# A change to a kernel

A Trainium2 kernel in raw Bass. Each change is traced through the code before it is run; then its result is given, and at the end why.

## The inputs

From the reference program:

~~~python
kernel_name = 'mk_cond_seq_d2_seqx_r8_4e9589'
~~~

The reference program's inputs, by name, type and shape:

~~~text
x: float32 [16, 128, 144]
cond_1152: float32 [16, 144]
L0_cond_w_adaln: float32 [144, 864]
L0_cond_b_adaln: float32 [864]
L0_cond_w_qkv: float32 [144, 432]
L0_cond_b_qkv: float32 [432]
L0_cond_w_proj: float32 [144, 144]
L0_cond_b_proj: float32 [144]
L0_cond_w_gate: float32 [144, 4]
L0_cond_w1: float32 [4, 144, 576]
L0_cond_b1: float32 [4, 576]
L0_cond_w2: float32 [4, 576, 144]
L0_cond_b2: float32 [4, 144]
L1_cond_ln1_w: float32 [144]
L1_cond_ln1_b: float32 [144]
L1_cond_wq: float32 [144, 144]
L1_cond_wk: float32 [144, 144]
L1_cond_wv: float32 [144, 144]
L1_cond_wo: float32 [144, 144]
L1_cond_wo_b: float32 [144]
L1_cond_ln2_w: float32 [144]
L1_cond_ln2_b: float32 [144]
L1_cond_fc1_w: float32 [144, 576]
L1_cond_fc1_b: float32 [576]
L1_cond_fc2_w: float32 [576, 144]
L1_cond_fc2_b: float32 [144]
L1_cond_ada_w: float32 [144, 864]
L1_cond_ada_b: float32 [864]
~~~

## The kernel

This version passes the check below. Parts that the changes do not touch are left out, as marked.

~~~python
from contextlib import ExitStack
import concourse.bass as bass
from concourse import mybir
ALU = mybir.AluOpType
ACT = mybir.ActivationFunctionType
AX = mybir.AxisListType
F32 = mybir.dt.float32
F32R = mybir.dt.float32r
BF16 = mybir.dt.bfloat16
P = 128
BATCH, SEQ, C = 16, 128, 144
HEADS, HD = 16, 9
EXPERTS, HID = 4, 576
SCALE = HD ** -0.5
EPS = (1e-6, 1e-5)
CM = P
CR = C - CM
SLOT = 32
NS = P // SLOT
G = 4
NG = BATCH // G
# ... lines 22 to 28 stand in the diff
MROWS = SROWS + 2
CT = HD * HEADS
ROWS8 = 8 * HEADS
VW = 32
MT0 = EXPERTS * HID // P
MT1 = 5
MSET = (0, 1, 3, 4)
def build(nc, x, cond, w_adaln, b_adaln, w_qkv, b_qkv, w_proj, b_proj, w_gate, w1, b1, w2, b2,
          ln1_w, ln1_b, wq, wk, wv, wo, wo_b, ln2_w, ln2_b, fc1_w, fc1_b, fc2_w, fc2_b,
          ada_w, ada_b, out):
    qk_dram = nc.dram_tensor("qk_scratch", [G, 2, PARTS, CT, SEQ], BF16).ap()
    gate_dram = nc.dram_tensor("gate_scratch", [2, 2, BATCH, C], F32).ap()
    with ExitStack() as ctx:
        def sb(name, shape, dt=F32):
            return ctx.enter_context(nc.sbuf_tensor(name, shape, dt))
# ... lines 44 to 51 stand in the diff
        stats = sb("stats", [P, G, 6])
        msum, mdif, sq2, mean, vdif, vown = [sb(n, [P, G]) for n in
# ... lines 54 to 57 left out
        xn = sb("xn", [P, G, CM])
        xr = sb("xr", [P, G, NS, SLOT])
# ... lines 60 to 69 left out
        lnm = sb("lnm", [P, 4])
        lnr = sb("lnr", [P, 4])
        c_nat = sb("c_nat", [BATCH, C + 1])
        c_tmp = sb("c_tmp", [BATCH, 3 * C])
        cT = sb("cT", [P, BATCH])
        cTr = sb("cTr", [CR + 1, BATCH])
        gates = sb("gates", [BATCH, 2, 2 * C])
# ... lines 77 to 83 left out
        wqk_hi = [sb(f"wqk_hi{l}", [P, 2 * C], F32R) for l in range(2)]
        wqk_lo = [sb(f"wqk_lo{l}", [P, 2 * C], F32R) for l in range(2)]
        wqk_r = [sb(f"wqk_r{l}", [P, 2 * C], F32R) for l in range(2)]
        wv_r = [sb(f"wv_r{l}", [P, C], F32R) for l in range(2)]
        wo_m = [sb(f"wo_m{l}", [P, C]) for l in range(2)]
        wo_r = [sb(f"wo_r{l}", [CR + 1, C]) for l in range(2)]
# ... lines 90 to 101 left out
        w2_sb = sb("w2_sb", [P, EXPERTS * MT1, C])
# ... lines 103 to 105 left out
        hid4 = sb("hid4", [P, GT])
        NA = 6 * C
        ada_m = [hid[:, (2 * l) * NA:(2 * l + 1) * NA] for l in range(2)]
        ada_r = [hid[0:CR + 1, (2 * l + 1) * NA:(2 * l + 2) * NA] for l in range(2)]
        o = 4 * NA
        s1 = hid[:, o:o + N0]
        s1r = hid[:, o + N0:o + 2 * N0]
        o += 2 * N0
        sf = hid[:, o:o + N1]
        sfr = hid[:, o + N1:o + 2 * N1]
        parts = sb("parts", [P, 3, PARTS, GT], BF16)
        resid = sb("resid", [P, GT])
        QA = sb("QA", [P, G, HEADS, SEQ], BF16)
        KA = sb("KA", [P, G, HEADS, SEQ], BF16)
        V = sb("V", [P, G, HEADS, VW])
# ... lines 121 to 156 left out
        def need(eng, name, value):
            if isinstance(value, int) and value <= 0:
                return
            eng.wait_ge(s[name], value)
        def xt(t):
            return xs[:, bass.ds(t * C, C)] if not isinstance(t, int) else xs[:, t * C:(t + 1) * C]
        def col(tile, ph, t):
            return tile[:, ph, t:t + 1] if isinstance(t, int) else tile[:, ph, bass.ds(t, 1)]
        def following(ph, g):
# ... lines 166 to 172 stand in the diff
                own = k < G
                if pos + LEAD < QUADS * G or (own and not last):
                    yield "MAX", pos + LEAD
                if own:
                    yield "SCORE", pos
                if not last and pos in (3, 4, 5):
                    yield "QK_PARTS", pos - 3
                if not last and pos in (5, 8, 12):
                    yield "LOAD", (1, (5, 8, 12).index(pos))
                if pos - 1 < QUADS * G and not (first and pos == 0):
                    yield "PV", pos - 1
                if q == 2 and (k + 1 < G or (own and not last)):
# ... lines 185 to 192 stand in the diff
                if pos == 0:
                    yield "V3", 0
# ... lines 195 to 214 stand in the diff
                    yield "QK", t
                    yield "QK_PARTS", t
                for j in range(G):
                    yield "LOAD", (0, j)
# ... lines 219 to 235 stand in the diff
                    yield "LOGITS", 0
                if not (first and m < 4):
                    yield "UP", m
                if L == 0 and m == 6:
                    yield "LOGITS_T", 0
                if L == 0 and m == 10:
                    yield "MIX", 0
# ... lines 243 to 257 left out
        def phases(eng, setup, attention, mlp):
            def group(order, stage, L, g):
                for what, i in order:
                    if what == "MLP":
                        mlp(*i, L, 0)
                    elif what == "START":
                        attention(*i, L + 1, 0, True)
                    else:
                        stage(what, i, L, g)
            setup()
# ... lines 268 to 274 stand in the diff
                group(mlp_order(L, True, False), mlp, L, 0)
                with eng.Fori(1, NG - 1) as g:
                    group(mlp_order(L, False, False), mlp, L, g)
                group(mlp_order(L, False, True), mlp, L, NG - 1)
        def after(ph, g):
            return (ph + 1, 0) if isinstance(g, int) and g == NG - 1 else (ph, g + 1)
        def inputs_used(eng, ph, g):
            if isinstance(g, int) and g == 0:
# ... lines 283 to 287 left out
        def rows(t):
            return P if t < 2 else 2 * HEADS
# ... lines 290 to 296 left out
        def _(sp):
# ... lines 298 to 301 left out
            def load_ada(L, w, b):
                done = s[f"ld_ada{L}"]
                sp.dma_start(ada_m[L], w[0:CM, :]).then_inc(done, 16)
                sp.dma_start(ada_r[L][0:CR, :], w[CM:C, :]).then_inc(done, 16)
                sp.dma_start(ada_r[L][CR:CR + 1, :], b.unsqueeze(0)).then_inc(done, 16)
            load_ada(0, w_adaln, b_adaln)
            sp.dma_start(sq[0][:, :], w_qkv[0:CM, :]).then_inc(s["ld_qkv0"], 16)
            need(sp, "zeroed", 1)
            for k in range(NS):
# ... lines 311 to 329 stand in the diff
                        sp.dma_start(sqr[1][SLOT * k:SLOT * k + CR, i * C:(i + 1) * C],
                                     w[CM:C, :]).then_inc(s["ld_qkv1"], 16)
                e = w1.rearrange("e c h -> c e h")
# ... lines 333 to 340 stand in the diff
                    sp.dma_start(s1r[a:a + CR, :].rearrange("p (e h) -> p e h", e=EXPERTS),
                                 e[CM:C]).then_inc(s["ld_w1"], 16)
                    sp.dma_start(s1r[a + CR:a + CR + 1, :], b1f).then_inc(s["ld_w1"], 16)
                    sp.dma_start(sgr[a:a + CR, :], w_gate[CM:C, :]).then_inc(s["ld_w1"], 16)
                    sp.dma_start(sfr[a:a + CR, :], fc1_w[CM:C, :]).then_inc(s["ld_f1"], 16)
                    sp.dma_start(sfr[a + CR:a + CR + 1, :], fc1_b.unsqueeze(0)).then_inc(s["ld_f1"], 16)
                half = P // 2
                for e in range(EXPERTS):
                    m, odd = MT1 * e, e % 2
                    sp.dma_start(w2_sb[:, m + odd:m + odd + 4, :],
                                 w2[e, odd * half:odd * half + 4 * P, :].rearrange("(m p) c -> p m c", p=P)
                                 ).then_inc(s["ld_w2"], 16)
                    if odd:
                        sp.dma_start(w2_sb[half:P, m, :], w2[e, 0:half, :]).then_inc(s["ld_w2"], 16)
                    else:
                        sp.dma_start(w2_sb[0:half, m + 4, :], w2[e, 4 * P:HID, :]).then_inc(s["ld_w2"], 16)
                sp.dma_start(b2_sb[:, :, :], b2.partition_broadcast(P)).then_inc(s["ld_w2"], 16)
                sp.dma_start(f2_sb[:, 0:4, :],
                             fc2_w[0:4 * P, :].rearrange("(m p) c -> p m c", p=P)).then_inc(s["ld_w2"], 16)
                sp.dma_start(f2_sb[0:HID - 4 * P, 4, :], fc2_w[4 * P:HID, :]).then_inc(s["ld_w2"], 16)
                sp.dma_start(f2_sb[HID - 4 * P:HID - 4 * P + 1, 4, :],
                             fc2_b.unsqueeze(0)).then_inc(s["ld_w2"], 16)
# ... lines 363 to 375 left out
            def load_qk(a, j):
# ... lines 377 to 385 left out
                for p in range(PARTS):
                    r = p * PARTS * HD
                    sp.dma_start(KA[r:r + PARTS * HD, j, :, :].rearrange("p h t -> p (h t)"),
                                 qk_dram[j, 1, p].rearrange("(d h) t -> d (h t)", h=HEADS)
                                 .partition_broadcast(PARTS)).then_inc(qk_ld[j], 16)
            def load_gate(L, which, g, dst, name, done, count):
                need(sp, done, count)
# ... lines 393 to 411 stand in the diff
                if what == "LOAD":
                    load_qk(a + i[0], i[1])
            def mlp(what, i, L, g):
                m = NG * L + g
                if what == "GATE_LOAD":
                    load_gate(L, 1, g, g_mlp, "g_mlp_ld", "x_mlp", G * m)
                if what == "DOWN" and i == G - 1 and L == 1:
                    need(sp, "x_mlp", G * m + G)
                    t = G * g
                    ov = out.rearrange("b p c -> p b c")
                    dst = ov[:, t:t + G, :] if isinstance(g, int) else ov[:, bass.ds(t, G), :]
# ... lines 423 to 429 stand in the diff
            gp = nc.gpsimd
            gp.memset(ident[:, :], 0.0)
            gp.memset(identb[:, :], 0.0)
            gp.memset(xr[:, :, :, :], 0.0)
            gp.memset(minus_half[:, :], -0.5)
            gp.memset(lnr[:, 0:1], 1.0)
            gp.memset(lnr[:, 1:2], 0.0)
            gp.memset(lnr[:, 2:3], 1.0)
            gp.memset(lnr[:, 3:4], 0.0).then_inc(s["pooled"], 1)
            pool.wait_ge(s["pooled"], 1)
            for m in (ident, identb):
                gp.affine_select(out=m[:, :], in_=m[:, :], compare_op=ALU.not_equal, fill=1.0, base=0,
                                 pattern=[[-1, P]], channel_multiplier=1)
            gp.memset(xr[:, :, :, CR:CR + 1], 1.0).then_inc(s["pooled"], 1)
            gp.memset(V[:, :, :, :], 0.0).then_inc(s["pooled"], 1)
            pool.wait_ge(s["pooled"], 3)
# ... lines 446 to 451 stand in the diff
                                 ALU.subtract).then_inc(s["split_s"], 1)
                pool.wait_ge(s["split_s"], 3 * n + 1)
                for i in range(2):
                    a = SLOT * (2 * i + 1)
                    gp.tensor_tensor(rest[a:a + SLOT, :], srcr[a:a + SLOT, :],
                                     rest[a:a + SLOT, :].bitcast(F32),
                                     ALU.subtract).then_inc(s["split_s"], 1)
                    pool.wait_ge(s["split_s"], 3 * n + 2 + i)
            def inverse_deviation(ph, g):
                n = NG * ph + g
                need(pool, "aggr_s", n + 1)
                gp.tensor_tensor(rstd[:, :], var_eps[:, :], minus_half[:, :],
                                 ALU.pow).then_inc(s["rstd_s"], 1)
# ... lines 465 to 469 left out
            def attention(what, i, L, g, start=False):
# ... lines 471 to 483 left out
            def mlp(what, i, L, g):
# ... lines 485 to 490 left out
                for j in range(G):
# ... lines 492 to 494 left out
                    wcol = cw[:, j, :].unsqueeze(2).to_broadcast([P, EXPERTS, C])
                    need(pool, "b2_s", 3 * t - 1)
                    gp.tensor_tensor(bw[:, :, :], b2_sb[:, :, :], wcol, ALU.mult).then_inc(s["b2_s"], 1)
                    need(pool, "b2_s", 3 * t + 1)
                    gp.tensor_tensor(bw2[:, :, :], bw[:, 0:2, :], bw[:, 2:4, :],
                                     ALU.add).then_inc(s["b2_s"], 1)
                    need(pool, "b2_s", 3 * t + 2)
# ... lines 502 to 508 stand in the diff
            def h_main(ph, g):
                n = NG * ph + g
                inputs_used(act, ph, g)
                if isinstance(n, int) and n == 0:
                    act.wait_ge(s["mod_read"], 1)
                need(act, "T_done", 2 * n + 1)
                for j in range(G):
                    t = G * g + j
                    last = sc.activation(h32[:, j * SEQ:(j + 1) * SEQ], PREP[:, j * SEQ:(j + 1) * SEQ],
                                         ACT.Identity, bias=col(b_main, ph, t), scale=col(a_main, ph, t))
                last.then_inc(s["h_main"], 1)
            def h_round(ph, g, rest):
                n = NG * ph + g
                if rest:
                    need(act, "h_rest", n + 1)
                    sc.copy(hR[:, :], r32[:, :]).then_inc(s["r_hi"], 1)
# ... lines 525 to 536 stand in the diff
                sc.copy(parts[0:n, t, 1, :], resid[0:n, :]).then_inc(s["part_b"], 1)
            def v_out(a, k):
                need(act, "v_mm", 2 * a + k + 1)
                if isinstance(a, int) and a == 0 and k == 0:
                    act.wait_ge(s["pooled"], 4)
                if k == 0:
                    need(act, "pv_mm", 16 * (a - 1) + 12)
                    sc.copy(V[:, 0:G - 1, :, 0:HD].rearrange("p j h d -> p (j h) d"),
                            PREP[:, 0:(G - 1) * C].rearrange("p (h d) -> p h d", d=HD)
                            ).then_inc(s["v_ready"], 1)
                else:
                    need(act, "v3_ready", a)
                    sc.copy(v_last[:, :], PREP[:, 0:C]).then_inc(s["v_ready"], 1)
# ... lines 550 to 554 left out
            def m_out(B, j):
                need(act, "mt_mm", B + 1)
                need(act, "m_ld", 16 * B)
                sc.copy(mT[:, :], SMALL[0:2 * HEADS, 0:SEQ // 2].bitcast(BF16)).then_inc(s["mt_c"], 1)
# ... lines 559 to 565 left out
            def o_out(B, j):
                need(act, "pv_mm", 4 * B + 4)
                need(act, "o_T", B)
                sc.copy(osb[:, :], bank[O_BANK[j % 2]][:, :]).then_inc(s["o_ev"], 1)
            def a_out(B, o_bank):
                need(act, "a_T", B + 1)
                need(act, "proj_mm", B)
                sc.copy(aT[:, :], o_bank[:, 0:SEQ])
                sc.copy(aTr[:, :], o_bank[0:CR + 1, SEQ:2 * SEQ]).then_inc(s["a_c"], 1)
            def gates_out(L):
# ... lines 576 to 589 stand in the diff
                if what == "SCORE":
                    exp_quad(16 * a + i, i % 2)
# ... lines 592 to 595 left out
                if what == "ATT_T":
                    a_out(G * a + i, bank[O_BANK[i % 2]])
                if what == "V":
# ... lines 599 to 601 left out
                if what == "H_MAIN":
                    h_main(*after(2 * L, g))
# ... lines 604 to 613 stand in the diff
                        act.wait_ge(s["ld_w1"], 16 * (2 + 3 * NS))
                        sc.copy(w1_hi[:, :], s1)
                        sc.copy(w1_r[:, :], s1r).then_inc(s["wsplit"], 1)
                    if g == NG - 1 and what == "GATE_LOAD":
                        act.wait_ge(s["ld_f1"], 16 * (1 + 2 * NS))
                        for dst, src in ((wg_hi[:, :], sg[:, :]), (wg_r[:, :], sgr[:, :]),
                                         (f1_hi[:, :], sf), (f1_r[:, :], sfr)):
                            last = sc.copy(dst, src)
                        last.then_inc(s["wsplit"], 1)
            def mlp(what, i, L, g):
                if what == "LOGITS":
                    need(act, "gl_mm", g + 1)
                    need(act, "lg_T", g)
                    sc.copy(lgT[:, :], SMALL[0:EXPERTS, :]).then_inc(s["gl_c"], 1)
# ... lines 628 to 635 left out
                if what == "UP" and L == 1:
# ... lines 637 to 641 left out
                    dst = hid[:, i * GT:(i + 1) * GT] if i < 4 else hid4[0:n, :]
                    sc.activation(dst, bank[i % 4][0:n, :], ACT.Gelu).then_inc(s["f1_gelu"], 1)
                if what == "MIX":
                    need(act, "gate_e", g + 1)
                    sc.activation(ex[:, :, :], dl[:, :, :], ACT.Exp).then_inc(s["gate_x"], 1)
                if what == "H_MAIN":
                    h_main(*after(2 * L + 1, g))
                if what in ("H_REST", "H_SPLIT"):
                    h_round(*after(2 * L + 1, g), what == "H_SPLIT")
            def start():
                setup()
# ... lines 653 to 658 stand in the diff
            v = nc.vector
            done = [0]
# ... lines 661 to 664 left out
            def weights(L):
                dve.wait_ge(s["ld_qkv%d" % L], NQKV[L])
                for src, dst in ((sq[L], wp32), (sqr[L], wr32)):
                    sv = src[:, 0:2 * C].rearrange("p (w h d) -> p w d h", w=2, d=HD)
                    for w in range(2):
                        v.tensor_copy(dst[:, w * ROWS8:(w + 1) * ROWS8].rearrange("p (d h) -> p d h", d=8),
                                      sv[:, w, 0:8, :])
                    last = v.tensor_copy(dst[:, 2 * ROWS8:2 * C].rearrange("p (w h) -> p w h", w=2),
                                         sv[:, :, 8, :])
                step(last)
                v.tensor_copy(wqk_hi[L][:, :], wp32[:, :])
                v.tensor_copy(wqk_r[L][:, :], wr32[:, :])
                step(v.tensor_copy(wv_r[L][:, :], sqr[L][:, 2 * C:3 * C]))
                v.tensor_tensor(wqk_lo[L][:, :], wp32[:, :], wqk_hi[L][:, :].bitcast(F32), ALU.subtract)
                for k in (1, 3):
                    a, b = SLOT * k, SLOT * (k + 1)
                    v.tensor_tensor(wqk_r[L][a:b, :], wr32[a:b, :], wqk_r[L][a:b, :].bitcast(F32),
                                    ALU.subtract)
                    last = v.tensor_tensor(wv_r[L][a:b, :], sqr[L][a:b, 2 * C:3 * C],
                                           wv_r[L][a:b, :].bitcast(F32), ALU.subtract)
                last.then_inc(s["qk_weights"], 1)
                dve.wait_ge(s["qk_weights"], L + 1)
            def modulation(L):
# ... lines 688 to 694 stand in the diff
                    shr, sclr = bk[:, 64 + 32 * i:80 + 32 * i], bk[:, 80 + 32 * i:96 + 32 * i]
                    v.tensor_scalar(a_main[:, ph, :], scl, 1.0, None, ALU.add)
                    v.tensor_copy(b_main[:, ph, :], sh)
                    v.tensor_scalar(a_rest[:, ph, :], sclr, mask[:, 0:1], mask[:, 1:2], ALU.mult, ALU.add)
                    step(v.tensor_scalar(b_rest[:, ph, :], shr, mask[:, 0:1], None, ALU.mult))
                    if L == 1:
                        for a, b, ln in ((a_main, b_main, lnm), (a_rest, b_rest, lnr)):
                            step(v.scalar_tensor_tensor(b[:, ph, :], a[:, ph, :], ln[:, 2 * i + 1:2 * i + 2],
                                                        b[:, ph, :], ALU.mult, ALU.add))
                            step(v.tensor_scalar(a[:, ph, :], a[:, ph, :], ln[:, 2 * i:2 * i + 1], None,
                                                 ALU.mult))
                v.tensor_copy(c_tmp[:, 0:1], c_tmp[:, C:C + 1]).then_inc(s["mod_read"], 1)
            def norm(ph, g):
# ... lines 708 to 728 left out
                v.scalar_tensor_tensor(vdif[:, :], mdif[:, :], 0.25, mdif[:, :], ALU.mult, ALU.mult)
                v.tensor_scalar(vown[:, :], sq2[:, :], 1.0 / C, EPS[ph // 2], ALU.mult,
# ... lines 731 to 736 stand in the diff
                    dve.wait_ge(s["pooled"], 2)
                for j in range(G):
                    x_ = xt(G * g + j)
                    v.tensor_scalar(xn[:, j, :], x_[:, 0:CM], mean[:, j:j + 1], rstd[:, j:j + 1],
                                    ALU.subtract, ALU.mult)
                    last = v.tensor_scalar(xr[:, j, :, 0:CR],
                                           x_[:, CM:C].unsqueeze(1).to_broadcast([P, NS, CR]),
                                           mean[:, j:j + 1], rstd[:, j:j + 1], ALU.subtract, ALU.mult)
                last.then_inc(s["normed"], 1)
            def h_rest(ph, g):
# ... lines 747 to 749 left out
                for j in range(G):
                    t = G * g + j
                    last = v.tensor_scalar(r32[:, j * SEQ:(j + 1) * SEQ], PREP[:, j * SEQ:(j + 1) * SEQ],
                                           col(a_rest, ph, t), col(b_rest, ph, t), ALU.mult, ALU.add)
                last.then_inc(s["h_rest"], 1)
            def h_split(ph, g):
                n = NG * ph + g
                need(dve, "h_hi", n + 1)
                v.tensor_tensor(hlo[:, :], h32[:, :], hhi[:, :].bitcast(F32), ALU.subtract)
                need(dve, "r_hi", n + 1)
# ... lines 760 to 770 stand in the diff
                if q == 0:
                    need(dve, "msplit", 2 * B)
                v.tensor_reduce(mx[:, HQ * q:HQ * (q + 1)],
                                bank[S_BANK[q % 2]][:, :].rearrange("p (h k) -> p h k", k=SEQ),
# ... lines 775 to 799 left out
            def gating(g):
# ... lines 801 to 803 left out
                v.tensor_copy(lg[:, :, :].rearrange("p j e -> p (j e)"),
                              SMALL[:, 0:G * EXPERTS]).then_inc(s["gate_s"], 1)
# ... lines 806 to 835 left out
            def experts_residual(g, j, pair):
# ... lines 837 to 842 left out
                for e in (2 * pair, 2 * pair + 1):
# ... lines 844 to 846 left out
                    src = bank[O_BANK[e // 2]][:, (e % 2) * C:(e % 2 + 1) * C]
# ... lines 848 to 867 left out
            def setup():
                v.memset(sqr[0][:, :], 0.0)
                v.memset(sqr[1][:, :], 0.0).then_inc(s["zeroed"], 1)
                v.memset(c_nat[:, C:C + 1], 1.0)
                step(v.memset(mask[:, :], 0.0))
# ... lines 873 to 892 stand in the diff
                a = NG * L + g
# ... lines 894 to 912 stand in the diff
                    attention_residual(a + i // G, G * g + i, B + i, i % G, bank[O_BANK[i % 2]])
# ... lines 914 to 919 stand in the diff
                    h_split(*after(2 * L + 1, g))
# ... lines 921 to 931 left out
        def _(pe):
            te = nc.tensor
            def transposes(ph, g, rest):
# ... lines 935 to 940 left out
                for j in range(G):
                    src = xr[:, j, :, :].rearrange("p s c -> p (s c)") if rest else xn[:, j, :]
                    last = te.transpose(PREP[:, j * SEQ:(j + 1) * SEQ], src, ident[:, :])
                last.then_inc(s["T_done"], 1)
            def product(dst, hi, lo, rest, cols):
                te.matmul(dst, lo[:, cols], hhi[:, :], start=True, stop=False)
# ... lines 947 to 959 stand in the diff
                else:
                    need(pe, "v_ready", 2 * a + 1)
                for c, j in enumerate(((0, 1, 2), (3,))[k]):
                    dst, tok = PREP[:, c * C:(c + 1) * C], slice(j * SEQ, (j + 1) * SEQ)
                    te.matmul(dst, h32[:, tok], sq[L][:, 2 * C:3 * C], start=True, stop=False)
                    last = te.matmul(dst, hR[:, tok], wv_r[L][:, :], start=False, stop=True)
# ... lines 966 to 1006 left out
            def att_T(B, o_bank):
                need(pe, "an_s", B + 1)
                te.transpose(o_bank[:, 0:SEQ], an[:, 0:CM], ident[:, :])
                te.transpose(o_bank[0:CR + 1, SEQ:2 * SEQ], an[:, CM:C + 1], ident[:, :]).then_inc(s["a_T"], 1)
            def project(L, B, o_bank):
                need(pe, "a_c", B + 1)
# ... lines 1013 to 1045 stand in the diff
                if L == 1 and start and what == "MAX" and i == 0:
                    need(pe, "gelu", MT0 * NG)
                    need(pe, "gate_s", 4 * NG)
# ... lines 1049 to 1058 stand in the diff
                    need(pe, "v_ready", 2 * a + 2)
                    transposes(*after(2 * L, g), False)
                if what == "H_REST":
# ... lines 1062 to 1074 stand in the diff
                    scores_T(B + i // QUADS, i // QUADS % G, i % QUADS)
                if what == "PV":
                    weigh(a + i // (QUADS * G), B + i // QUADS, i // QUADS % G, i % QUADS)
                if what == "OUT_T":
                    out_T(B + i, bank[O_BANK[i % 2]])
# ... lines 1080 to 1097 left out
            def down_experts(g, j, pair):
# ... lines 1099 to 1103 left out
                for e in (2 * pair, 2 * pair + 1):
                    dst = bank[O_BANK[pair]][:, (e % 2) * C:(e % 2 + 1) * C]
# ... lines 1106 to 1110 left out
            def down(g, j):
# ... lines 1112 to 1115 left out
                dst = bank[O_BANK[j % 2]][:, 0:C]
                for m in range(MT1):
                    n = P if m < 4 else HID - 4 * P + 1
                    src = hid[:, m * GT + j * SEQ:m * GT + (j + 1) * SEQ] if m < 4 \
# ... lines 1120 to 1122 left out
            def mlp(what, i, L, g):
# ... lines 1124 to 1173 left out
~~~

## The check

Each version is built for the chip and then run in the instruction-level simulator with its race detector on. The run must end, and the outputs must be finite and agree with the reference within bounds. A version can fail by a data race, a semaphore race, a deadlock, NaN or inf, wrong values, a read of memory that it has not written, or a refusal by the build. The simulator fills memory that was never written with NaN and refuses most reads of bytes that still belong to an earlier tile. The race detector takes semaphore waits and drains, with what follows from them, as order. Queue order serves between TensorE's matmuls and transposes, except in the row-tile case below; on another engine it does not order a compute instruction's write after an earlier compute instruction's read, whatever the distance. It also counts as data races, when nothing orders them, two engines on one PSUM bank and 32-partition quadrant, reads included; two matmuls from different row tiles of one tiling mode into one bank and quadrant; and two Pool instructions in which different Q7 cores both read or both write the same 16 partitions, the cores being counted from each operand's start partition. A wait on an engine's compute instruction covers its earlier compute instructions. Most reads of SBUF or PSUM bytes last written under another tensor's name are refused, padding included.

## Change 1, to the kernel above

~~~diff
--- before.py
+++ after.py
@@ -22,7 +22,7 @@
 GT = G * SEQ
 QUADS = 4
 HQ = HEADS // QUADS
-AHEAD = 2
+AHEAD = 3
 LEAD = 6
 PARTS = 3
 SROWS = PARTS * PARTS * HD
@@ -44,8 +44,10 @@
         def sem(name):
             return ctx.enter_context(nc.semaphore(name))
         bank = [ctx.enter_context(nc.psum_tensor(f"bank{i}", [P, 512], F32)) for i in range(8)]
-        MOD_BANK = (0, 3)
         S_BANK, ST_BANK, O_BANK, PREP, SMALL = (0, 1), (2, 3), (4, 5), bank[6], bank[7]
+        MOD_BANK = (bank[0][:, 0:P], SMALL[:, P // 2:P // 2 + P])
+        GATE_BANK = (bank[4][:, 0:2 * C], SMALL[:, 3 * P // 2:3 * P // 2 + 2 * C])
+        START_BANK = (PREP, bank[1], bank[2])
         xs = sb("xs", [P, BATCH * C])
         ident = sb("ident", [P, P])
         identb = sb("identb", [P, P], BF16)
@@ -166,7 +168,7 @@
             if isinstance(g, int) and g == NG - 1:
                 return (ph + 1, 0) if ph < 3 else None
             return ph, g + 1
-        def attention_order(first, last):
+        def attention_order(first, last, mod_too=False):
             tail = mlp_prefix(last)
             for pos in range(0 if first else -AHEAD, QUADS * (G + 1) if last else QUADS * G - AHEAD):
                 k, q = pos // QUADS, pos % QUADS
@@ -185,8 +187,11 @@
                     yield "MAX_T", k + 1
                 if not (first and k < 1) and q > 0:
                     yield ("OUT_T", "ATT_T", "PROJ")[q - 1], k - 1
+                if pos == -3:
+                    yield "V", (0, 1)
+                    yield "NORM", 1
                 if pos == -2:
-                    yield "NORM", 1
+                    yield "NORM_APPLY", 1
                 if pos == -1:
                     yield "LOAD", (0, 3)
                     yield "H_MAIN", 1
@@ -195,20 +200,23 @@
                     yield "H_REST", 1
                 if pos == 1:
                     yield "H_SPLIT", 1
-                if pos == 5:
+                if pos == 3:
                     yield "GATE_LOAD", 0
                 if not last and pos in (2, 3, 4):
                     yield "QK", pos - 2
-                if not last and pos in (12, 13):
-                    yield "V", (1, pos - 12)
+                if not last and pos == 12:
+                    yield "V", (1, 0)
+                if mod_too and 7 <= pos < 7 + MOD_STEPS:
+                    yield "MOD", pos - 7
                 if not own:
                     yield from tail[q]
+        MOD_STEPS = 5
         def mlp_prefix(last):
             if not last:
                 return None
             return [[("MLP", s_) for s_ in part] for part in
-                    (OVERLAP[0:3], OVERLAP[3:4], OVERLAP[4:5], OVERLAP[5:])]
-        OVERLAP = [("GATE_LOAD", 0), ("NORM", 1), ("UP", 0), ("UP", 1), ("UP", 2), ("UP", 3)]
+                    (OVERLAP[0:4], OVERLAP[4:5], OVERLAP[5:6], OVERLAP[6:])]
+        OVERLAP = [("GATE_LOAD", 0), ("NORM", 1), ("NORM_APPLY", 1), ("UP", 0), ("UP", 1), ("UP", 2), ("UP", 3)]
         def attention_start(L):
             if L == 0:
                 for t in range(3):
@@ -219,17 +227,20 @@
                 yield "V", (0, 0)
                 yield "V", (0, 1)
             yield "NORM", 1
+            yield "NORM_APPLY", 1
             for p in range(LEAD):
                 yield "MAX", p
                 if p == 2:
                     yield "H_MAIN", 1
                 if p == 3:
                     yield "MAX_T", 0
+            yield "STARTED", 0
         def mlp_order(L, first, last):
             if not first:
                 yield "GATE_LOAD", 0
                 if not (last and L == 1):
                     yield "NORM", 1
+                    yield "NORM_APPLY", 1
             tiles = MT0 if L == 0 else MT1
             for m in range(tiles):
                 if L == 0 and m == 4:
@@ -268,7 +279,7 @@
             for L in range(2):
                 for what, i in attention_start(L):
                     attention(what, i, L, 0, True)
-                group(attention_order(True, False), attention, L, 0)
+                group(attention_order(True, False, mod_too=L == 0), attention, L, 0)
                 with eng.Fori(1, NG - 1) as g:
                     group(attention_order(False, False), attention, L, g)
                 group(attention_order(False, True), attention, L, NG - 1)
@@ -311,19 +322,19 @@
                 sp.dma_start(sqr[0][SLOT * k:SLOT * k + CR, :], w_qkv[CM:C, :]).then_inc(s["ld_qkv0"], 16)
                 sp.dma_start(sqr[0][SLOT * k + CR:SLOT * k + CR + 1, :],
                              b_qkv.unsqueeze(0)).then_inc(s["ld_qkv0"], 16)
-            load_ada(1, ada_w, ada_b)
-            need(sp, "pooled", 1)
-            for i, v in enumerate((ln1_w, ln1_b, ln2_w, ln2_b)):
-                sp.dma_start(lnm[:, i:i + 1], v[0:CM].unsqueeze(1)).then_inc(s["ld_ln"], 16)
-                for k in range(NS):
-                    sp.dma_start(lnr[SLOT * k:SLOT * k + CR, i:i + 1],
-                                 v[CM:C].unsqueeze(1)).then_inc(s["ld_ln"], 16)
             sp.dma_start(xd[:, G:], xv[:, G:]).then_inc(s["ld_x"], 16)
-            for L, (w, b) in enumerate(((w_proj, b_proj), (wo, wo_b))):
-                sp.dma_start(wo_m[L][:, :], w[0:CM, :]).then_inc(s["ld_wo"], 16)
-                sp.dma_start(wo_r[L][0:CR, :], w[CM:C, :]).then_inc(s["ld_wo"], 16)
-                sp.dma_start(wo_r[L][CR:CR + 1, :], b.unsqueeze(0)).then_inc(s["ld_wo"], 16)
             def load_late():
+                for L, (w, b) in enumerate(((w_proj, b_proj), (wo, wo_b))):
+                    sp.dma_start(wo_m[L][:, :], w[0:CM, :]).then_inc(s["ld_wo"], 16)
+                    sp.dma_start(wo_r[L][0:CR, :], w[CM:C, :]).then_inc(s["ld_wo"], 16)
+                    sp.dma_start(wo_r[L][CR:CR + 1, :], b.unsqueeze(0)).then_inc(s["ld_wo"], 16)
+                load_ada(1, ada_w, ada_b)
+                need(sp, "pooled", 1)
+                for i, v in enumerate((ln1_w, ln1_b, ln2_w, ln2_b)):
+                    sp.dma_start(lnm[:, i:i + 1], v[0:CM].unsqueeze(1)).then_inc(s["ld_ln"], 16)
+                    for k in range(NS):
+                        sp.dma_start(lnr[SLOT * k:SLOT * k + CR, i:i + 1],
+                                     v[CM:C].unsqueeze(1)).then_inc(s["ld_ln"], 16)
                 for i, w in enumerate((wq, wk, wv)):
                     sp.dma_start(sq[1][:, i * C:(i + 1) * C], w[0:CM, :]).then_inc(s["ld_qkv1"], 16)
                     for k in range(NS):
@@ -333,8 +344,7 @@
                 sp.dma_start(s1.rearrange("p (e h) -> p e h", e=EXPERTS), e[0:CM]).then_inc(s["ld_w1"], 16)
                 sp.dma_start(sg[:, :], w_gate[0:CM, :]).then_inc(s["ld_w1"], 16)
                 sp.dma_start(sf, fc1_w[0:CM, :]).then_inc(s["ld_f1"], 16)
-                need(sp, "zeroed", 2)
-                need(sp, "pooled", 4)
+                need(sp, "pooled", 5)
                 b1f = b1.rearrange("e h -> (e h)").unsqueeze(0)
                 for k in range(NS):
                     a = SLOT * k
@@ -393,19 +403,20 @@
                 src = gate_dram[L, which, bass.ds(G * g, G), :] if not isinstance(g, int) \
                     else gate_dram[L, which, G * g:G * (g + 1), :]
                 sp.dma_start(dst[:, :, :], src.partition_broadcast(P)).then_inc(s[name], 16)
-            def setup():
-                load_late()
+            def store_gates(L):
+                need(sp, "gate_c", 2 * L + 2)
+                sp.dma_start(gate_dram[L].rearrange("w b c -> b w c"),
+                             gates[:, L, :].rearrange("b (w c) -> b w c", w=2)).then_inc(s["gate_st"], 16)
+                need(sp, "gate_st", 16 * (L + 1))
             def attention(what, i, L, g, start=False):
                 a = NG * L + g
                 if what == "GATE_LOAD":
                     load_gate(L, 0, g, g_att, "g_att_ld", "x_att", G * a)
-                if start and what == "MAX" and i == LEAD - 1 and L == 0:
-                    for l in range(2):
-                        need(sp, "gate_c", 2 * l + 2)
-                        sp.dma_start(gate_dram[l].rearrange("w b c -> b w c"),
-                                     gates[:, l, :].rearrange("b (w c) -> b w c", w=2)
-                                     ).then_inc(s["gate_st"], 16)
-                    need(sp, "gate_st", 32)
+                if L == 0 and what == "STARTED":
+                    store_gates(0)
+                    load_late()
+                if what == "MOD" and i == MOD_STEPS - 1:
+                    store_gates(1)
                 nxt = a if start else a + 1
                 if what == "QK_PARTS":
                     store_parts(nxt, i)
@@ -423,7 +434,7 @@
                     src = xs[:, t * C:(t + G) * C] if isinstance(g, int) \
                         else xs[:, bass.ds(t * C, G * C)]
                     sp.dma_start(dst, src.rearrange("p (b c) -> p b c", c=C)).then_inc(s["st_out"], 16)
-            phases(sp, setup, attention, mlp)
+            phases(sp, lambda: None, attention, mlp)
             sp.wait_ge(s["st_out"], 16 * NG)
         @block.gpsimd
         def _(pool):
@@ -446,6 +457,10 @@
             gp.memset(V[:, :, :, HD:HD + 1], 1.0)
             gp.memset(sgr[:, :], 0.0)
             gp.memset(beat[:, :, :, :], 0.0)
+            gp.memset(s1r, 0.0)
+            gp.memset(sfr, 0.0)
+            gp.memset(w2_sb[:, MT1 - 1:MT1 + 1, :], 0.0)
+            gp.memset(w2_sb[:, 3 * MT1 - 1:3 * MT1 + 1, :], 0.0)
             gp.memset(an[:, C:C + 1], 1.0).then_inc(s["pooled"], 1)
             def split(n, hi, lo, rest, src, srcr):
                 gp.tensor_tensor(lo[:, :], src, hi[:, :].bitcast(F32),
@@ -502,7 +517,13 @@
                     need(pool, "acc_s", 4 * (t - 2) + 1)
                     gp.tensor_tensor(bias2[:, j % 2, :], bw2[:, 0, :], bw2[:, 1, :],
                                      ALU.add).then_inc(s["b2_s"], 1)
-            phases(pool, lambda: inverse_deviation(0, 0), attention, mlp)
+            def setup():
+                inverse_deviation(0, 0)
+                pool.wait_ge(s["pooled"], 4)
+                pool.wait_ge(s["rstd_s"], 1)
+                gp.memset(KA[64:96, :, :, :], -1.0).then_inc(s["pooled"], 1)
+                pool.wait_ge(s["pooled"], 5)
+            phases(pool, setup, attention, mlp)
         @block.scalar
         def _(act):
             sc = nc.scalar
@@ -525,12 +546,12 @@
                 else:
                     need(act, "h_main", n + 1)
                     sc.copy(hhi[:, :], h32[:, :]).then_inc(s["h_hi"], 1)
-            def part_a(a, t):
+            def part_a(a, t, src):
                 n = P if t < 2 else 2 * HEADS
                 if t == 0:
                     need(act, "scr_w", 192 * a)
                 need(act, "qk_mm", 3 * a + t + 1)
-                sc.copy(parts[0:n, t, 0, :], PREP[0:n, :]).then_inc(s["part_a"], 1)
+                sc.copy(parts[0:n, t, 0, :], src[0:n, :]).then_inc(s["part_a"], 1)
             def part_b(a, t):
                 n = P if t < 2 else 2 * HEADS
                 need(act, "part_r", 3 * a + t + 1)
@@ -576,14 +597,13 @@
                 act.wait_ge(s["mod_mm"], 3 * L + 3)
                 for w in range(2):
                     sc.copy(gates[:, L, w * C:(w + 1) * C],
-                            bank[O_BANK[L]][0:BATCH, w * C:(w + 1) * C]).then_inc(s["gate_c"], 1)
+                            GATE_BANK[L][0:BATCH, w * C:(w + 1) * C]).then_inc(s["gate_c"], 1)
             def setup():
                 act.wait_ge(s["ld_c"], 16)
                 sc.activation(c_tmp[:, C:2 * C], c_nat[:, 0:C], ACT.Exp, scale=-1.0).then_inc(s["silu"], 1)
                 act.wait_ge(s["cond_T"], 1)
                 sc.copy(cT[:, :], SMALL[:, 0:BATCH])
                 sc.copy(cTr[:, :], SMALL[0:CR + 1, BATCH:2 * BATCH]).then_inc(s["cond_c"], 1)
-                gates_out(0)
             def attention(what, i, L, g, start=False):
                 a = NG * L + g
                 nxt = a if start else a + 1
@@ -604,10 +624,10 @@
                 if what in ("H_REST", "H_SPLIT"):
                     h_round(*after(2 * L, g), what == "H_SPLIT")
                 if what == "QK":
-                    part_a(nxt, i)
+                    part_a(nxt, i, START_BANK[i] if start else PREP)
                 if what == "QK_PARTS":
                     part_b(nxt, i)
-                if start and what == "MAX" and i == LEAD - 1 and L == 0:
+                if what == "MOD" and i == MOD_STEPS - 1:
                     gates_out(1)
                 if L == 0 and not start and isinstance(g, int):
                     if g == 0 and what == "QK_PARTS" and i == 2:
@@ -653,6 +673,7 @@
                 h_main(0, 0)
                 h_round(0, 0, False)
                 h_round(0, 0, True)
+                gates_out(0)
             phases(act, start, attention, mlp)
         @block.vector
         def _(dve):
@@ -688,7 +709,7 @@
                 dve.wait_ge(s["mod_mm"], 3 * L + 1)
                 if L == 1:
                     dve.wait_ge(s["ld_ln"], NLN)
-                bk = bank[MOD_BANK[L]]
+                bk = MOD_BANK[L]
                 for i in range(2):
                     ph = 2 * L + i
                     sh, scl = bk[:, 32 * i:32 * i + 16], bk[:, 32 * i + 16:32 * i + 32]
@@ -731,6 +752,8 @@
                                 ALU.add).then_inc(s["vars_s"], 1)
                 need(dve, "vars_s", n + 1)
                 v.tensor_tensor(var_eps[:, :], vdif[:, :], vown[:, :], ALU.add).then_inc(s["aggr_s"], 1)
+            def norm_apply(ph, g):
+                n = NG * ph + g
                 need(dve, "rstd_s", n + 1)
                 need(dve, "T_done", 2 * n)
                 if isinstance(n, int) and n == 0:
@@ -760,11 +783,11 @@
                 half = slice(2 * SLOT, P)
                 v.tensor_tensor(hR[half, :], r32[half, :], hR[half, :].bitcast(F32),
                                 ALU.subtract).then_inc(s["h_ready"], 1)
-            def part_r(a, t):
+            def part_r(a, t, src):
                 n = P if t < 2 else 2 * HEADS
                 need(dve, "part_a", 3 * a + t + 1)
                 need(dve, "part_c", 3 * a + t)
-                v.tensor_tensor(resid[0:n, :], PREP[0:n, :], parts[0:n, t, 0, :],
+                v.tensor_tensor(resid[0:n, :], src[0:n, :], parts[0:n, t, 0, :],
                                 ALU.subtract).then_inc(s["part_r"], 1)
             def row_max(B, q):
                 need(dve, "s_mm", 4 * B + q + 1)
@@ -873,20 +896,16 @@
                 for k in range(NS):
                     v.memset(mask[SLOT * k:SLOT * k + CR, 0:1], 1.0)
                     v.memset(mask[SLOT * k:SLOT * k + CR + 1, 1:2], 1.0)
-                v.memset(KA[64:96, :, :, :], -1.0)
-                v.memset(hid4[64:65, :], 1.0)
-                v.memset(w2_sb[:, MT1 - 1:MT1 + 1, :], 0.0)
-                v.memset(w2_sb[:, 3 * MT1 - 1:3 * MT1 + 1, :], 0.0)
-                v.memset(s1r, 0.0)
-                v.memset(sfr, 0.0).then_inc(s["zeroed"], 1)
                 dve.wait_ge(s["silu"], 1)
                 step(v.tensor_scalar(c_tmp[:, 0:C], c_tmp[:, C:2 * C], 1.0, None, ALU.add))
                 step(v.reciprocal(c_tmp[:, 2 * C:3 * C], c_tmp[:, 0:C]))
                 v.tensor_tensor(c_nat[:, 0:C], c_nat[:, 0:C], c_tmp[:, 2 * C:3 * C],
                                 ALU.mult).then_inc(s["silu"], 1)
                 norm(0, 0)
+                norm_apply(0, 0)
                 modulation(0)
                 weights(0)
+                v.memset(hid4[64:65, :], 1.0)
                 h_rest(0, 0)
                 h_split(0, 0)
             def attention(what, i, L, g, start=False):
@@ -894,19 +913,21 @@
                 B = G * a
                 if what == "NORM":
                     norm(*after(2 * L, g))
+                if what == "NORM_APPLY":
+                    norm_apply(*after(2 * L, g))
                 if what == "H_REST":
                     h_rest(*after(2 * L, g))
                 if what == "H_SPLIT":
                     h_split(*after(2 * L, g))
                 if what == "QK":
-                    part_r(a if start else a + 1, i)
+                    part_r(a if start else a + 1, i, START_BANK[i] if start else PREP)
                 if what == "MAX":
                     row_max(B + i // QUADS, i % QUADS)
                     if i % QUADS == QUADS - 1:
                         max_split(B + i // QUADS)
-                    if start and i == LEAD - 1 and L == 0:
-                        modulation(1)
-                        weights(1)
+                if what == "MOD" and i == MOD_STEPS - 1:
+                    modulation(1)
+                    weights(1)
                 if what == "OUT_T":
                     normalise(B + i, bank[O_BANK[i % 2]])
                 if what == "PROJ":
@@ -914,6 +935,8 @@
             def mlp(what, i, L, g):
                 if what == "NORM":
                     norm(*after(2 * L + 1, g))
+                if what == "NORM_APPLY":
+                    norm_apply(*after(2 * L + 1, g))
                 if what == "H_REST":
                     h_rest(*after(2 * L + 1, g))
                 if what == "H_SPLIT":
@@ -947,13 +970,14 @@
                 te.matmul(dst, hi[:, cols], hlo[:, :], start=False, stop=False)
                 te.matmul(dst, rest[:, cols], hR[:, :], start=False, stop=False)
                 return te.matmul(dst, hi[:, cols], hhi[:, :], start=False, stop=True)
-            def qk(ph, g, a, L, t):
+            def qk(ph, g, a, L, t, dst):
                 if t == 0:
                     need(pe, "h_ready", NG * ph + g + 1)
                     need(pe, "qk_weights", L + 1)
-                need(pe, "part_r", 3 * a + t)
+                if dst is PREP:
+                    need(pe, "part_r", 3 * a + t)
                 cols = slice(t * ROWS8, (t + 1) * ROWS8 if t < 2 else 2 * C)
-                product(PREP[0:rows(t), :], wqk_hi[L], wqk_lo[L], wqk_r[L], cols).then_inc(s["qk_mm"], 1)
+                product(dst[0:rows(t), :], wqk_hi[L], wqk_lo[L], wqk_r[L], cols).then_inc(s["qk_mm"], 1)
             def values(a, L, k):
                 if k == 0:
                     need(pe, "part_r", 3 * a + 3)
@@ -1013,33 +1037,38 @@
                 te.matmul(o_bank[:, 0:C], aTr[:, :], wo_r[L][:, :], start=True, stop=False)
                 te.matmul(o_bank[:, 0:C], aT[:, :], wo_m[L][:, :], start=False,
                           stop=True).then_inc(s["proj_mm"], 1)
-            def modulation(L):
+            def modulation(L, steps):
                 pe.wait_ge(s[f"ld_ada{L}"], NADA)
-                bk = bank[MOD_BANK[L]]
+                bk = MOD_BANK[L]
                 def modulate(dst, lo, n):
                     te.matmul(dst, ada_m[L][:, lo:lo + n], cT[:, :], start=True, stop=False)
                     return te.matmul(dst, ada_r[L][:, lo:lo + n], cTr[:, :], start=False, stop=True)
-                for i, k in enumerate(MSET):
-                    modulate(bk[:, 16 * i:16 * i + 16], k * C, CM)
-                    for n in range(NS):
-                        last = modulate(bk[SLOT * n:SLOT * (n + 1), 64 + 16 * i:80 + 16 * i],
-                                        k * C + CM, SLOT)
-                last.then_inc(s["mod_mm"], 1)
-                for w, k in enumerate((2, 5)):
-                    dst = bank[O_BANK[L]][0:BATCH, w * C:(w + 1) * C]
-                    te.matmul(dst, cT[:, :], ada_m[L][:, k * C:(k + 1) * C], start=True, stop=False)
-                    te.matmul(dst, cTr[:, :], ada_r[L][:, k * C:(k + 1) * C], start=False,
-                              stop=True).then_inc(s["mod_mm"], 1)
+                for i in steps:
+                    if i < len(MSET):
+                        k = MSET[i]
+                        modulate(bk[:, 16 * i:16 * i + 16], k * C, CM)
+                        for n in range(NS):
+                            last = modulate(bk[SLOT * n:SLOT * (n + 1), 64 + 16 * i:80 + 16 * i],
+                                            k * C + CM, SLOT)
+                        if i == len(MSET) - 1:
+                            last.then_inc(s["mod_mm"], 1)
+                        continue
+                    for w, k in enumerate((2, 5)):
+                        dst = GATE_BANK[L][0:BATCH, w * C:(w + 1) * C]
+                        te.matmul(dst, cT[:, :], ada_m[L][:, k * C:(k + 1) * C], start=True, stop=False)
+                        te.matmul(dst, cTr[:, :], ada_r[L][:, k * C:(k + 1) * C], start=False,
+                                  stop=True).then_inc(s["mod_mm"], 1)
             def setup():
-                pe.wait_ge(s["pooled"], 4)
+                pe.wait_ge(s["pooled"], 2)
                 pe.wait_ge(s["silu"], 2)
                 te.transpose(SMALL[:, 0:BATCH], c_nat[:, 0:CM], ident[0:BATCH, 0:BATCH])
                 te.transpose(SMALL[0:CR + 1, BATCH:2 * BATCH], c_nat[:, CM:C + 1],
                              ident[0:BATCH, 0:BATCH]).then_inc(s["cond_T"], 1)
                 pe.wait_ge(s["cond_c"], 1)
-                modulation(0)
+                modulation(0, range(4))
                 transposes(0, 0, False)
                 transposes(0, 0, True)
+                modulation(0, (4,))
             def attention(what, i, L, g, start=False):
                 a = NG * L + g
                 B = G * a
@@ -1049,10 +1078,8 @@
                 if L == 1 and what == "PV" and i == 0 and isinstance(g, int) and g == 0:
                     need(pe, "acc_s", 4 * BATCH)
                 if L == 0 and isinstance(g, int) and g == 0 and not start:
-                    if what == "SCORE" and i == 1:
-                        need(pe, "mod_read", 2)
                     if what == "PV" and i == 0:
-                        need(pe, "gate_c", 4)
+                        need(pe, "gate_c", 2)
                     if what == "PROJ" and i == 0:
                         need(pe, "ld_wo", 16 * 6)
                 if what == "H_MAIN":
@@ -1062,13 +1089,13 @@
                     transposes(*after(2 * L, g), True)
                 if what == "QK":
                     if start:
-                        qk(2 * L, g, a, L, i)
+                        qk(2 * L, g, a, L, i, START_BANK[i])
                     else:
-                        qk(2 * L, g + 1, a + 1, L, i)
+                        qk(2 * L, g + 1, a + 1, L, i, PREP)
                 if what == "V":
                     values(a + i[0], L, i[1])
-                    if start and L == 0 and i[1] == 1:
-                        modulation(1)
+                if what == "MOD":
+                    modulation(1, (i,))
                 if what == "MAX":
                     scores(a + i // (QUADS * G), B + i // QUADS, i // QUADS % G, i % QUADS)
                 if what == "SCORE":
~~~

### Trace

1. Hunks in order.
- `AHEAD` 2→3: the group loop starts at pos -3 and ends at 12.
- `MOD_BANK` becomes `bank[0][:, 0:128]` and `SMALL[:, 64:192]`; `GATE_BANK` is `bank[4][:, 0:288]` and `SMALL[:, 192:480]`; `START_BANK` is (PREP, bank[1], bank[2]).
- `attention_order`: `V (0,1)` and `NORM` at -3, new `NORM_APPLY` at -2, `GATE_LOAD` 5→3, `V (1,0)` at 12 only, `MOD` steps 0..4 at pos 7..11 of L=0, g=0.
- `OVERLAP`, `attention_start`, `mlp_order` gain `NORM_APPLY`; a `STARTED` event is new.
- SP: `wo`, `ada1`, `ln` loads move into `load_late`, now run at `STARTED`; the waits `zeroed 2`, `pooled 4` become `pooled 5`; `store_gates` per layer.
- Pool: takes over the memsets of `s1r`, `sfr`, `w2_sb`, `KA[64:96]`; `pooled` reaches 5.
- ACT and DVE: `part_a`/`part_r` take a source; `gates_out(0)` moves later; `gates_out(1)`, `modulation(1)`, `weights(1)` move to `MOD` 4; `norm` is split; the `hid4` memset moves.
- PE: `qk` waits `part_r` only for PREP; `modulation` runs in steps; setup waits `pooled 2`; the `mod_read 2` wait is dropped; `gate_c` 4→2.

2. `pooled` and PE setup. Increments: 1 (`lnr`), 2 (`xr` ones column), 3 (`V` zero), 4 (`an`), 5 (`KA`). The `affine_select` on `ident` and `identb` precedes the memset that gives 2, so `pooled 2` covers both. Can 2 be met by the third increment? Both come from one engine, and `dve.wait_ge(s["pooled"], 2)` already exists. Value 5 follows `pool.wait_ge(s["pooled"], 4)`. SP's `pooled 5` covers `sgr`, `s1r`, `sfr` and `w2_sb` before their loads. `zeroed` now ends at 1, and the printed wait `need(sp, "zeroed", 1)` is met.

3. `KA[64:96]` on Pool. SROWS = 3·3·9 = 81. `load_qk` writes KA rows r = 0, 27, 54, each 27 deep, so rows 0..80, overlapping the memset on 64..80. The loads must follow the memset. Formerly this came from `zeroed 2` in `load_late` at SP setup; now `load_late` runs at `STARTED`, after the four `LOAD (0, j)`, so `pooled 5` on SP comes too late. Another chain is needed: start emits `NORM 1` only after the loads, so `rstd_s 2` does not help. `load_qk` depends on `store_parts`, which depends on `parts[:, t, 2]` and `part_c`. The writer of part 2 and the waits in `load_qk` are left out; Pool's `attention` is left out as well. If Pool writes part 2, its `wait_ge(pooled, 5)` in setup orders everything; ACT writes parts 0 and 1, DVE only `resid`, and the printed DVE `attention` has no `QK_PARTS`. No printed line decides this.

4. `START_BANK`. L=0: `qk` t=0 into PREP waits `h_ready 1`; t=1 writes bank[1], t=2 bank[2], fresh. ACT `part_a` then DVE `part_r` (waiting `part_a`) are serial on each bank. The next writers of bank[1] and bank[2] are `scores` and `scores_T`; before them `values(0,0,0)` waits `part_r 3a+3 = 3`, covering all three reads. For L=1 the start runs inside the MLP tail (`START`); bank[1] and bank[2] then hold `UP` outputs `bank[i % 4]` read by ACT Gelu. With MT0 = 18, the last tiles 16, 17 use banks 0 and 1, and 14 uses bank 2. The `gelu` wait is printed only at `MAX 0`. Where `START QK` sits in `mlp_order`, and the L=0 `UP` code, are left out, so this stays open.

5. `modulation(0, (4,))` into bank[4]: `mod_mm` goes 1, then 2, 3; ACT `gates_out(0)` waits 3 and gives `gate_c` 2; PE waits `gate_c 2` before `PV 0` writes O_BANK. `h_main(0,0)` waits `mod_read 1`, which needs only `mod_mm 1`. No cycle. Bank[0] is read by DVE `modulation(0)` before `h_ready 1`, which PE awaits.

6. Dropped `mod_read 2`. It protected bank[3], which is no longer used for modulation. The DVE `modulation(1)` also wrote `a_main[:, 2..3]`, first read much later through DVE-dependent waits.

7. SMALL at `MOD`. PE writes SMALL columns 64..191 at pos 7..10 (all four quadrants), and columns 192..479 on partitions 0..15 at pos 11. SMALL also carries the max transpose: `m_out` waits `mt_mm B+1` and reads `SMALL[0:32, 0:64]` on ACT, quadrant 0. `MAX_T` is yielded at q == 2: pos 2, 6, 10. At pos 10 PE emits `MAX 16`, `SCORE 10`, `PV 9`, `MAX_T 3`, `ATT_T 1`, then `MOD 3`. ACT at pos 10 runs `exp_quad`, `m_out` (B=3), `a_out`. `modulation(1, (3,))` waits only `ld_ada1`. `att_T` waits `an_s`, from DVE `normalise` of pos 9, earlier than `m_out`. So nothing orders ACT's read of SMALL quadrant 0 against PE's matmuls `bk[:, 48:64]` and `bk[0:32, 112:128]`. The Trainium skill, "PSUM — Partial Sum Buffer", states that two engines on one bank and quadrant collide even at disjoint columns. The call site of `m_out` is left out, but its own lines read SMALL after `mt_mm`, and PE has no wait between `MAX_T 3` and `MOD 3` that could follow that read.

8. The same at pos 6→7: `MAX_T 2` at pos 6, `MOD 0` at pos 7. Between them PE has `PV 6` and `PROJ 0`; `project` waits `a_c`, which ACT's `a_out` of pos 6 raises after `m_out` in its queue. A wait on an engine's compute instruction covers its earlier compute instructions, so `MOD 0` is ordered. Likewise `PROJ 1` at pos 11 orders `MOD 4`. Only `MOD 3` lacks such a wait.

9. Readers of SMALL at `MOD` 4. DVE `modulation(1)` waits `mod_mm 3L+1 = 4`, raised by `MOD 3`, then reads `SMALL[:, 64:192]`. PE's `MOD 4` writes `SMALL[0:16, 192:480]` with no wait on `mod_read`, and ACT `gates_out(1)` reads the same bank, quadrant 0, after `mod_mm 6`, with no order against DVE's reads. DVE does not wait `mod_mm 6`. These are two further unordered pairs on bank 7, quadrant 0.

10. Deadlock check. `GATE_LOAD` at pos 3 follows `store_gates(0)` at `STARTED`, which waits `gate_st 16`. `store_gates(1)` waits `gate_c 4`, from `mod_mm 6`, which needs `ld_ada1`, issued at `STARTED`. `ld_wo` is issued there too, before `PROJ 0`. `V (0,1)` at pos -3 now precedes `H_MAIN` at -1, whose wait `v_ready 2a+2` is met for g=1: start gives 2, pos 12 gives 3, pos -3 gives 4.

11. Weighing. Steps 3 and 4 are open on unseen lines, and both would also be data races. Steps 7 and 9 are unordered on every schedule, since the detector counts two engines on one bank and quadrant without semaphore order; they fall in L=0, g=0 at pos 10 and 11, before any value fault could show. The forecast is a data race on bank 7 (SMALL).

Verdict before the run: it fails with a data race (chance of passing: 7 in 100).

### Result

The version failed with a data race.

~~~text
PsumBankConflict: PSUM bank conflict (core 0): Activation READ(bank7) and the earlier PE WRITE(bank7) both use PSUM bank 7, partitions 0-31, and nothing orders them: the earlier instruction is PE instruction #296 and engine Activation is only synchronized with PE instructions through #292.
Prior Instruction I-5013 :  PE Matmult out=[dt.float32@bank7_set+112:[[512, 128], [1, 16]]] in=[dt.float32@cTr_set:[[16, 17], [1, 16]], dt.float32@hid_set+3168:[[9216, 17], [1, 128]]] start_tensor_calc=False stop_tensor_calc=True tile_size=(32, 128) tile_position=(0, 0) 
Current Instruction I-964 : ACT TensorCopy wait:S[m_ld]>=48 out=[dt.bfloat16@mT_set:[[128, 32], [1, 128]]] in=[dt.bfloat16@bank7_set:[[1024, 32], [1, 128]]]  update:S[mt_c]++1
~~~

## Trying a fix

Step 7 found it. The wait `m_ld>=48` is `m_out` with B=3, reading bank 7, partitions 0-31. The PE write `bank7_set+112` is `bk[:, 48:64]` of `MOD` 3. Nothing orders #296 with that read. Step 9's pairs at `MOD` 4 need a wait too.

~~~diff
--- before.py
+++ after.py
@@ -1096,4 +1096,8 @@
                     values(a + i[0], L, i[1])
                 if what == "MOD":
+                    if i == len(MSET) - 1:
+                        need(pe, "mt_c", B + G)
+                    if i == MOD_STEPS - 1:
+                        need(pe, "mod_read", 2)
                     modulation(1, (i,))
                 if what == "MAX":
~~~

`mt_c` 4 comes from `m_out` with B=3, whose `mt_mm` 4 PE raises before `MOD` 3. `mod_read` 2 needs only `mod_mm` 4, raised by `MOD` 3, so neither wait closes a visible cycle. ACT then reads the gates after `mod_mm` 6, behind the DVE reads. The next `MAX_T` likely follows both readers through left-out waits. The chief risk is step 4's banks at the second start, and scratch used by the moved `weights(1)`. Chance of passing: 72 in 100.

The patched version passed the check.

The patched version passed, so the run bears out that the added waits order the bank 7 accesses; it was not run on a chip. Neither wait was tested alone, so the `mod_read` wait is not proven necessary by a run. `mod_read` 2 does not need `mod_mm` 4 alone: DVE's `modulation(1)` also waits for `ld_ln`, whose loads SP issues at `STARTED`, so this closes no cycle either. The patch cures the fault and keeps the regions in SMALL. It gives up the overlap of `MOD` 4 with DVE's `modulation(1)` reads. The pass shows no race of the next `MAX_T` with either reader in the simulator; which left-out waits order it is not shown.

## Why change 1 failed

The rule is the one in the Trainium skill, "PSUM — Partial Sum Buffer": two engines must not use one bank and 32-partition quadrant unordered, even at disjoint columns.

The original kernel kept the L=1 modulation in bank[3], and PE waited for `mod_read` 2 before `SCORE 1`. Its gates lay in bank[5], and `gate_c` 4 held back `PV 0`.

On a chip, overlapping accesses raise `PSUM_COLLISION` (status 1004) and the colliding read can return wrong data.

The trace in hindsight. The forecast was right. Step 7 decided it and named the reported pair.

Steps 7 and 8 rested on the left-out call site of `m_out`; the message confirms that its read is not ordered with `MOD` 3. Step 4 took `bank[i % 4]`, printed for L=1 only, as the L=0 mapping, and step 10 relied on the unprinted call of `v_out`.

No run tested the two further pairs of step 9 alone. The patched version orders both with `mod_read` 2: PE waits for it before `MOD` 4, and ACT reads the gates only after `mod_mm` 6, which follows. The doubts of steps 3 and 4 concern lines that the patched version keeps, so its pass closes them for the simulator only.

To carry over. When matmul outputs are moved into free columns of a PSUM bank that is already in use, list every TensorE, ScalarE and VectorE access to that bank and quadrant at each schedule position, the readers of the moved outputs included. Any two on different engines, two reads as well, need a semaphore chain between them, because disjoint columns give no protection.
